# A change to a kernel

A Trainium2 kernel in raw Bass. Each change is traced through the code before it is run; then its result is given, and at the end why.

## The inputs

The reference program's inputs, by name, type and shape:

~~~text
x: float32 [100000, 128]
src: int32 [50000]
dst: int32 [50000]
edge_attr_16: float32 [50000, 16]
edge_weight: float32 [50000]
L0_gnn_lin_w: float32 [3, 128, 128]
L0_gnn_edge_w1: float32 [3, 16, 128]
L0_gnn_edge_b1: float32 [3, 128]
L0_gnn_edge_w2: float32 [3, 128, 128]
L0_gnn_edge_b2: float32 [3, 128]
L0_gnn_bias: float32 [3, 128]
L0_gnn_ln_w: float32 [3, 128]
L0_gnn_ln_b: float32 [3, 128]
L1_gnn_W: float32 [128, 128]
~~~

## The kernel

This version passes the check below. Parts that the changes do not touch are left out, as marked.

~~~python
import concourse.bass as bass
from concourse import mybir
from contextlib import ExitStack
N = 100000
E = 50000
D = 128
DE = 16
LAYERS = 3
P = 128
GT = 4
GROUPS = -(-E // (P * GT))
ITERS = GROUPS // 2
TILES = GROUPS * GT
EP = TILES * P
GE = GT * P
DUMP = N + 1
ROWS_OUT = DUMP + GE
SKIP = 2 * N
LN_EPS = 1e-5
FAR = 2.0 * EP
XP, CHUNKS = 125, GROUPS + 2
CR = N // (XP * CHUNKS)
assert XP * CHUNKS * CR == N
CW = CR * D
TQ = TILES // GT
STAGED_BEFORE = GROUPS * (2 + LAYERS) + 1
class Count:
    def __init__(self, sem, per=1, credit=None):
        self.sem, self.per = sem, per
        self.credit = 2 * per if credit is None else credit
    def done(self, n, k=None):
        return n * self.per + (self.credit + (self.per if k is None else k))
    def free(self, n):
        return n * self.per + (self.credit - self.per)
def gnn(nc, t):
    f32, i32 = mybir.dt.float32, mybir.dt.int32
    ALU, ACT = mybir.AluOpType, mybir.ActivationFunctionType
    ctx = ExitStack()
    with ctx:
        def sb(name, shape, dt=f32):
            return ctx.enter_context(nc.sbuf_tensor(name, shape, dt))
        def ps(name):
            return ctx.enter_context(nc.psum_tensor(name, [P, GE], f32))
        def sem(name):
            return ctx.enter_context(nc.semaphore(name))
# ... lines 46 to 74 left out
        src_a = sb("src_a", [P, TILES], i32)
# ... lines 76 to 89 left out
        before = sb("before", [P, GT * GE])
# ... lines 91 to 104 left out
        stage_idx = sb("stage_idx", [P, 2 * GT], i32)
        stage_idx2 = sb("stage_idx2", [P, 2 * GT], i32)
        stage_idx3 = sb("stage_idx3", [P, 2 * GT], i32)
        stage_row = sb("stage_row", [P, 2 * 2 * GT])
# ... lines 109 to 131 left out
        def sums(q, b, rows=P):
            return psU[q][b % 2][0:rows, (b // 2) * P:(b // 2 + 1) * P]
        def dram(name, shape, dt=f32):
            return nc.dram_tensor(name, shape, dt, kind="Internal").ap()
        node_tab = dram("node_tab", (N, 2))
# ... lines 137 to 165 left out
        own_in = [sem("own_in0"), sem("own_in1")]
        own_kept = Count(sem("own_kept"))
# ... lines 168 to 173 left out
        staged = sem("staged")
# ... lines 175 to 201 left out
        y_ready = Count(sem("y_ready"))
        act_done = Count(sem("act_done"))
        h_ready = Count(sem("h_ready"))
        x1_ready = Count(sem("x1_ready"))
# ... lines 206 to 213 left out
        eqs_ready = Count(sem("eqs_ready"))
        M_done = Count(sem("M_done"))
        m_ready = Count(sem("m_ready"))
        C_done = Count(sem("C_done"))
        c_ready = Count(sem("c_ready"))
        def G(l, i, q):
            return i * 2 + (GROUPS * l + q)
        def cut(buf, q, b, w=P):
            return buf[:, (q * GT + b) * w:(q * GT + b + 1) * w]
        def part(buf, q, w=GE):
            return buf[:, q * w:(q + 1) * w]
        def shift(i, q, d):
            if isinstance(i, int) and not 0 <= i * 2 + q + d < GROUPS:
                return None
            return i + (q + d) // 2, (q + d) % 2
        def bodies(engine, body):
            for i in range(-2, 1):
                body(i, None)
            with engine.Fori(1, ITERS - 2) as i:
                body(i, 1)
            for i in range(ITERS - 2, ITERS + 1):
                body(i, None)
        block = ctx.enter_context(nc.Block())
        @block.sync
        def _(sp):
            def load(dst, src):
                sp.dma_start(dst, src).then_inc(loaded, 16)
            load(dst_b[:, :], t["dst_b"])
            load(dst_b_prev[:, :], t["dst_b_prev"])
            load(dst_b_next[:, :], t["dst_b_next"])
            for k in range(3):
                load(pos_b[:, k * TILES:(k + 1) * TILES], t["pos_b"][k])
            load(ident[:, :], t["ident"])
            load(src_a[:, :], t["src_a"])
            load(dst_a[:, :], t["dst_a"])
            load(dst_a_prev[:, :], t["dst_a_prev"])
            load(dump_a[:, :], t["dump_a"])
            load(ew_a[:, :], t["ew_a"])
            load(before[:, :], t["before"])
            load(lin_w[:, :].rearrange("p (l d) -> p l d", l=LAYERS), t["lin_w"].rearrange("l p d -> p l d"))
            load(edge_w2[:, :].rearrange("p (l d) -> p l d", l=LAYERS), t["edge_w2"].rearrange("l p d -> p l d"))
# ... lines 255 to 257 left out
            load(ln_b[:, :], t["ln_b"].rearrange("(o l) d -> o (l d)", o=1).broadcast_to([P, LAYERS * D]))
            with nc.allow_non_contiguous_dma(reason="six columns"):
                load(ln_cols[:, 0:LAYERS], t["ln_w"].rearrange("l d -> d l"))
                load(ln_cols[:, LAYERS:2 * LAYERS], t["ln_b"].rearrange("l d -> d l"))
# ... lines 262 to 289 left out
            def load_x(c, q):
                sp.dma_start(part(xin, q, CW)[0:XP, :], xv[:, bass.ds(c * CW, CW)]).then_inc(x_in[q], 16)
            def store_based(c, q):
                sp.dma_start(ov[:, bass.ds(c * CW, CW)], part(xout, q, CW)[0:XP, :]).then_inc(base_out[q], 16)
            for q in range(2):
                load_x(q, q)
            with sp.Fori(0, ITERS) as i:
                for q in range(2):
# ... lines 298 to 300 left out
                    store_based(n, q)
                    sp.wait_ge(dup_done.sem, dup_done.free(n))
                    sp.dma_start(part(rows_src, q), t["src_row"][0:1, bass.ds(n * GE, GE)]
                                 .broadcast_to([P, GE])).then_inc(dup_rows[q], 16)
# ... lines 305 to 313 left out
            def load_attr(l, i, q):
                sp.wait_ge(R_done.sem, R_done.free(G(l, i, q)))
                sp.dma_start(part(attr, q), attr_d[:, bass.ds(i * (-2 * GE) + (GROUPS - 1 - q) * GE, GE)]
                             ).then_inc(attr_in[q], 16)
            def load_rows(l, i, q):
                at = i * (-2 * GE) + (GROUPS - 1 - q) * GE
                n = G(l, i, q)
                sp.wait_ge(eq_ready.sem, eq_ready.free(n))
                sp.dma_start(part(rows, q), t["dst_row"][0:1, bass.ds(at, GE)]
                             .broadcast_to([P, GE])).then_inc(rows_in[q], 16)
                sp.wait_ge(U_done.sem, U_done.free(n))
                sp.dma_start(part(rank3, q), rank3_d[:, bass.ds(at, GE)]).then_inc(rank3_in[q], 16)
            def x_dst_rows(i, q):
                return x_dst.rearrange("(c p) d -> p c d", p=P)[
                    :, bass.ds(i * (-2 * GT) + (GROUPS - 1 - q) * GT, GT), :]
            def x_dst_set(q):
                return part(xd, q).rearrange("p (b d) -> p b d", b=GT)
            def keep_x_dst(l, i, q):
                if l == LAYERS - 2:
                    sp.wait_ge(xd_in[q], i * (16 * GT) + 16 * GT)
                    sp.dma_start(x_dst_rows(i, q), x_dst_set(q)).then_inc(xd_stored[q], 16)
            def get_x_dst(l, i, q):
                if l == LAYERS - 1:
                    sp.wait_ge(x1_ready.sem, x1_ready.free(i * 2 + q))
                    sp.dma_start(x_dst_set(q), x_dst_rows(i, q)).then_inc(xd_loaded[q], 16)
            for l in range(LAYERS):
# ... lines 340 to 372 left out
            with sp.Fori(0, ITERS) as i:
                for q in range(2):
                    n = i * 2 + q
                    at = n * GE
                    sp.wait_ge(eqs_ready.sem, eqs_ready.free(n))
                    sp.wait_ge(M_done.sem, M_done.free(n))
                    sp.dma_start(part(rows, q), t["dst_row"][0:1, bass.ds(at, GE)]
                                 .broadcast_to([P, GE])).then_inc(v_loaded[q], 16)
# ... lines 381 to 386 left out
        def _(pool):
            steps = [0]
            def hold(s, value):
                if isinstance(value, int):
                    pool.wait_ge(s, value)
                    return
                r = pool.to_reg(value)
                pool.wait_ge(credits_, 1)
                pool.wait_ge(s, r)
            def peeled(body):
                body(0, True)
                with pool.Fori(1, ITERS) as i:
                    body(i, False)
            pool.memset(zeros[:, :], 0.0).then_inc(zeroed, 1)
            pool.memset(gat[:, :], 0.0)
            pool.memset(xd[:, :], 0.0)
            pool.memset(stage_row[:, :], 0.0)
            pool.memset(own[:, :], 0.0)
            pool.memset(carry[0:1, :], 0.0).then_inc(pool_step, 1)
            node_bound = pool.to_reg(N - 1)
            tab_bound = pool.to_reg(EP)
            out_bound = pool.to_reg(ROWS_OUT - 1)
# ... lines 409 to 412 left out
            def fill_node_tab(i, first):
                for q in range(2):
                    if not first:
                        hold(tab_free[q], i * (16 * GT))
                    pool.tensor_copy(part(stage_idx, q, GT), node_idx_b[:, bass.ds((i * 2 + q) * GT, GT)])
                    pool.tensor_copy(part(stage_row, q, 2 * GT),
                                     node_row_b[:, bass.ds((i * 2 + q) * (2 * GT), 2 * GT)]).then_inc(staged, 1)
                    hold(staged, i * 2 + (q + 1))
                    for b in range(GT):
                        pool.indirect_dma_start(
                            node_tab[:, :], bass.IndirectOffsetOnAxis(ap=cut(stage_idx, q, b, 1), axis=0),
                            cut(stage_row, q, b, 2), None, bounds_check=node_bound,
                            oob_is_err=False).then_inc(tab_free[q], 16)
            peeled(fill_node_tab)
            for q in range(2):
                pool.wait_ge(tab_free[q], 16 * GT * ITERS)
            pool.tensor_copy(part(stage_idx2, 0, GT), src_a[:, (GROUPS - 1) * GT:GROUPS * GT]).then_inc(staged, 1)
            hold(staged, 2 * ITERS + 1)
            steps[0] = 2 * ITERS + 1
            def fetch_own(q):
                for b in range(GT):
                    pool.indirect_dma_start(
                        cut(stage_row, q, b, 2), None, node_tab[:, :],
                        bass.IndirectOffsetOnAxis(ap=cut(stage_idx2, q, b, 1), axis=0),
                        bounds_check=node_bound, oob_is_err=False).then_inc(own_in[q], 16)
            fetch_own(0)
            for l in range(LAYERS):
                last = l == LAYERS - 1
                if l:
                    pool.wait_ge(srcs_ready, 1)
                    for q in range(2):
                        pool.wait_ge(stored[q], 16 + 16 * ITERS * l)
                if last:
                    for q in range(2):
                        pool.wait_ge(base_out[q], 16 * (CHUNKS // 2))
                    pool.wait_ge(edge_stored, 16 * 8)
                idx = src_a if l == 0 else src_row_idx
                table, bound = (t["x"], node_bound) if l == 0 else (h_tab[l - 1], tab_bound)
                def at(i, q):
                    return bass.ds(i * (-2 * GT) + (GROUPS - 1 - q) * GT, GT)
                def fetch(i, q, value):
                    read = T_done if l else g_ready
                    hold(read.sem, read.free(G(l, i, q)))
                    nx = shift(i, q, 1)
                    if l == 0 and nx:
                        hold(own_kept.sem, own_kept.free(nx[0] * 2 + nx[1]))
                        pool.tensor_copy(part(stage_idx2, nx[1], GT), src_a[:, at(*nx)])
                    if l == LAYERS - 2:
                        if shift(i, q, -2):
                            hold(xd_stored[q], i * 16)
                        pool.tensor_copy(part(stage_idx2, q, GT), dst_a[:, at(i, q)])
                    pool.tensor_copy(part(stage_idx, q, GT), idx[:, at(i, q)]).then_inc(staged, 1)
                    hold(staged, value)
                    for b in reversed(range(GT)):
                        pool.indirect_dma_start(
                            cut(gat, q, b), None, table[:, :],
                            bass.IndirectOffsetOnAxis(ap=cut(stage_idx, q, b, 1), axis=0),
                            bounds_check=bound, oob_is_err=False).then_inc(gathered[q], 16)
                    if l == 0 and nx:
                        fetch_own(nx[1])
                    if l == LAYERS - 2:
                        for b in range(GT):
                            pool.indirect_dma_start(
                                cut(xd, q, b), None, t["x"][:, :],
                                bass.IndirectOffsetOnAxis(ap=cut(stage_idx2, q, b, 1), axis=0),
                                bounds_check=node_bound, oob_is_err=False).then_inc(xd_in[q], 16)
                def send_x1(i, q, value):
                    hold(x1_ready.sem, x1_ready.done(i * 2 + q))
                    pool.tensor_copy(part(stage_idx3, q, GT), x1_idx[:, at(i, q)]).then_inc(staged, 1)
                    hold(staged, value)
                    for b in range(GT):
                        pool.indirect_dma_start(
                            out[:, :], bass.IndirectOffsetOnAxis(ap=cut(stage_idx3, q, b, 1), axis=0),
                            cut(x1, q, b), None, bounds_check=node_bound,
                            oob_is_err=False).then_inc(x1_out[q], 16)
                if not last:
                    for q in range(2):
                        fetch(0, q, steps[0] + q + 1)
                    with pool.Fori(1, ITERS - 1) as i:
                        for q in range(2):
                            fetch(i, q, i * 2 + (steps[0] + q + 1))
                    for q in range(2):
                        fetch(ITERS - 1, q, steps[0] + GROUPS - 1 + q)
                    steps[0] += GROUPS
                    continue
                for n in range(5):
                    fetch(n // 2, n % 2, steps[0] + n + 1)
                fetch(2, 1, steps[0] + 6)
                send_x1(0, 0, steps[0] + 7)
                steps[0] += 7
                with pool.Fori(3, ITERS) as i:
                    value = i * 4 + (steps[0] - 12)
                    fetch(i, 0, value + 1)
                    send_x1(i - 3, 1, value + 2)
# ... lines 507 to 516 left out
            for j in range(GT):
                pool.indirect_dma_start(
                    first_v[:, j * D:(j + 1) * D], None, v_tab[:, :],
                    bass.IndirectOffsetOnAxis(ap=first_idx[:, j:j + 1], axis=0),
                    bounds_check=tab_bound, oob_is_err=False).then_inc(firsts_in, 16)
            assert steps[0] == STAGED_BEFORE, steps[0]
            def stage_add(n, q):
                pool.tensor_copy(part(stage_idx, q, GT), add_idx[:, bass.ds(n * GT, GT)]).then_inc(staged, 1)
            def add_message(i, q, next_too=True):
                n = i * 2 + q
# ... lines 527 to 530 left out
                for b in range(GT):
                    pool.indirect_dma_start(
                        out[:, :], bass.IndirectOffsetOnAxis(ap=cut(stage_idx, q, b, 1), axis=0),
                        cut(ho, q, b), None, bounds_check=out_bound,
                        oob_is_err=True, compute_op=ALU.add).then_inc(added, 16)
                if next_too:
                    stage_add(n + 1, 1 - q)
# ... lines 538 to 544 left out
            add_message(ITERS - 1, 1, False)
            pool.wait_ge(added, 16 * GT * GROUPS)
        @block.vector
        def _(dve):
            v = nc.vector
            chain = [0]
            def link(ins):
                chain[0] += 1
                ins.then_inc(dve_step, 1)
                dve.wait_ge(dve_step, chain[0])
            for c in (sum_var, sum_root, row_var, row_root, own_kept, x_based, dup_done, normed, g_ready, T_done, hT_ready, R_done, rT_ready,
                      Z_done, zr_ready, z_ready, eq_ready, U_done, carried, stat_done, U_free, y_ready, act_done, h_ready,
# ... lines 557 to 630 left out
            def add_base(q):
                xi, xo = (part(buf, q, CW)[0:XP, :].rearrange("p (r d) -> p r d", d=D) for buf in (xin, xout))
                bb = base[0:XP, :].rearrange("p (o d) -> p o d", o=1).broadcast_to([XP, CR, D])
                v.tensor_tensor(xo, xi, bb, ALU.add).then_inc(x_based.sem, 1)
# ... lines 635 to 637 left out
            with dve.Fori(0, ITERS) as i:
                for q in range(2):
# ... lines 640 to 650 left out
                    add_base(q)
            dve.wait_ge(dup_done.sem, dup_done.done(GROUPS - 1))
            v.tensor_tensor(tmp_a[:, :], src_f[:, :], dump_a[:, :], ALU.subtract)
            link(v.tensor_scalar(earlier[:, :], earlier[:, :], 0.0, None, ALU.is_equal))
# ... lines 655 to 657 left out
            for l in range(LAYERS):
                first, last = l == 0, l == LAYERS - 1
                LW = slice(l * D, (l + 1) * D)
                K = (14, 8, 16)[l]
                turn = [None, 0, 0]
                def mark(ins):
                    if turn[0] is None:
                        chain[0] += 1
                        value = chain[0]
                    else:
                        turn[2] += 1
                        value = turn[0] * K + (chain[0] - turn[1] * K + turn[2])
                    ins.then_inc(dve_step, 1)
                    return value
                def after(value, alone=False):
                    settle(dve_step, value, alone)
                def step(ins, alone=False):
                    after(mark(ins), alone)
                def settle(s, value, alone=True):
                    if alone and not isinstance(value, int):
                        value = dve.to_reg(value)
                        dve.wait_ge(credits_, 1)
                    dve.wait_ge(s, value)
                def mvs(q):
                    return part(mv, q, 2 * GT).rearrange("p (b k) -> p b k", k=2)
                def scs(q):
                    return part(sc, q, 2 * GT).rearrange("p (b k) -> p b k", k=2)
                def scalars(i, q, c):
                    return cols[:, bass.ds(i * (-8 * GT) + (GROUPS - 1 - q) * (4 * GT), 4 * GT)].rearrange(
                        "p (b k) -> p b k", k=4)[:, :, c]
                def col(buf, q, b, c, w):
                    at = (q * GT + b) * w + c
                    return buf[:, at:at + 1]
                def row_stats(buf, q):
                    for b in range(GT):
                        ins = v.bn_stats(rstats[:, 6 * b:6 * b + 6], cut(buf, q, b))
                    return mark(ins)
                def row_vars(q, value):
                    after(value, alone=True)
                    r = part(rmv, q, 2 * GT).rearrange("p (b k) -> p b k", k=2)
                    for b in range(GT):
                        ins = v.bn_aggr(r[:, b, :], rstats[:, 6 * b:6 * b + 6])
                    ins.then_inc(row_var.sem, 1)
                def row_scales(q, at, done, extra):
                    r = part(rmv, q, 2 * GT).rearrange("p (b k) -> p b k", k=2)
                    s2 = part(rsc, q, 2 * GT).rearrange("p (b k) -> p b k", k=2)
                    dve.wait_ge(row_root.sem, row_root.done(at))
                    step(v.reciprocal(s2[:, :, 0], s2[:, :, 0]))
                    if extra is not None:
                        dve.wait_ge(own_in[q], extra)
                        own_dis = part(stage_row, q, 2 * GT).rearrange("p (b k) -> p b k", k=2)[:, :, 1]
                        step(v.tensor_tensor(s2[:, :, 0], s2[:, :, 0], own_dis, ALU.mult))
                    v.scalar_tensor_tensor(s2[:, :, 1], r[:, :, 0], -1.0, s2[:, :, 0],
                                           ALU.mult, ALU.mult).then_inc(done.sem, 1)
                def norm_stats(i, q):
                    dve.wait_ge(g_ready.sem, g_ready.free(G(l, i, q)))
                    dve.wait_ge(gathered[q], i * (16 * GT) + 16 * GT)
                    return row_stats(gat, q)
                def columns(i, q):
                    return mark(v.tensor_copy(part(stage_cols, q, 4 * GT),
                                              cols[:, bass.ds(i * (-8 * GT) + (GROUPS - 1 - q) * (4 * GT), 4 * GT)]))
                def equal(i, q, bs):
                    n = G(l, i, q)
                    if bs[0] == GT - 1:
                        dve.wait_ge(rows_in[q], i * 16 + (16 * (ITERS * l + 1)))
                        dve.wait_ge(U_done.sem, U_done.free(n))
                    for b in bs:
                        ins = v.tensor_scalar(cut(eq, q, b), cut(rows, q, b), col(stage_cols, q, b, 0, 4),
                                              None, ALU.is_equal)
                    if bs[-1] == 0:
                        ins.then_inc(eq_ready.sem, 1)
                def join(i, q):
                    n = G(l, i, q)
                    dve.wait_ge(zr_ready.sem, zr_ready.done(G(l - 1, i, q)))
                    for b in reversed(range(GT)):
                        zb = z[:, b * P:(b + 1) * P]
                        ins = v.scalar_tensor_tensor(cut(z2, q, b), psH[:, b * P:(b + 1) * P],
                                                     col(stage_cols, q, b, 3, 4), zb, ALU.mult, ALU.add)
                    ins.then_inc(z_ready.sem, 1)
                def take(i, q, s):
                    b = GT - 1 - s
                    dve.wait_ge(U_done.sem, U_done.done(G(l, i, q), s + 1))
                    v.tensor_copy(carry[0:1, LW], sums(q, b, 1)).then_inc(carried.sem, 1)
                    v.bn_stats(stats[:, 6 * b:6 * b + 6], sums(q, b)).then_inc(stat_done.sem, 1)
                def sum_vars(i, q):
                    n = G(l, i, q)
                    settle(stat_done.sem, stat_done.done(n))
                    for b in range(GT):
                        ins = v.bn_aggr(mvs(q)[:, b, :], stats[:, 6 * b:6 * b + 6])
                    step(ins)
                    dve.wait_ge(act_done.sem, act_done.free(n))
                    v.tensor_tensor(scs(q)[:, :, 0], mvs(q)[:, :, 1], scalars(i, q, 2), ALU.mult
                                    ).then_inc(sum_var.sem, 1)
                def scale1(i, q):
                    dve.wait_ge(sum_root.sem, sum_root.done(G(l, i, q)))
                    return mark(v.reciprocal(scs(q)[:, :, 0], scs(q)[:, :, 0]))
                def scale2(i, q):
                    return mark(v.tensor_tensor(scs(q)[:, :, 0], scs(q)[:, :, 0], scalars(i, q, 1), ALU.mult))
                def scale3(i, q):
                    v.scalar_tensor_tensor(scs(q)[:, :, 1], mvs(q)[:, :, 0], -1.0, scs(q)[:, :, 0],
                                           ALU.mult, ALU.mult).then_inc(y_ready.sem, 1)
                def centred(i, q):
                    for b in range(GT):
                        ins = v.scalar_tensor_tensor(cut(y, q, b), sums(q, b), col(mv, q, b, 0, 2),
                                                     ln_w[:, LW], ALU.subtract, ALU.mult)
                    ins.then_inc(U_free.sem, 1)
                def affine(i, q):
                    dve.wait_ge(U_free.sem, U_free.done(i * 2 + q))
                    for b in range(GT):
                        ins = v.scalar_tensor_tensor(cut(y, q, b), cut(y, q, b), col(sc, q, b, 0, 2),
                                                     ln_b[:, LW], ALU.mult, ALU.add)
                    return mark(ins)
                def make_x1(i, q):
                    dve.wait_ge(xd_loaded[q], i * 16 + 16)
                    if shift(i, q, -2):
                        dve.wait_ge(x1_out[q], i * (16 * GT))
                    dve.wait_ge(zz_ready.sem, zz_ready.free(i * 2 + q))
                    return mark(v.scalar_tensor_tensor(part(x1, q), part(y, q), 0.0, part(xd, q), ALU.max, ALU.add))
                def one(i, q):
                    this, before, nx, rows3 = (shift(i, q, d) for d in (0, -1, 1, 3))
                    rows3 = rows3 if first else None
                    if nx:
                        value = columns(*nx)
                    if before:
                        value = scale1(*before)
                    if this:
                        take(*this, 0)
                    if before or nx:
                        after(value)
                    if before:
                        value = scale2(*before)
                    if nx:
                        equal(*nx, (3, 2))
                    if before:
                        after(value)
                        if last:
                            centred(*before)
                        else:
                            scale3(*before)
                    if this:
                        take(*this, 1)
                    if nx:
                        equal(*nx, (1, 0))
                    if last and before:
                        y_value = affine(*before)
                    if this:
                        take(*this, 2)
                    if rows3:
                        r_value = norm_stats(*rows3)
                    if nx and not first:
                        join(*nx)
                    if last and before:
                        after(y_value)
                        x_value = make_x1(*before)
                    if this:
                        take(*this, 3)
                    if last and before:
                        after(x_value, alone=True)
                        r_value = row_stats(x1, before[1])
                    if this:
                        sum_vars(*this)
                    if rows3:
                        row_vars(rows3[1], r_value)
                        row_scales(rows3[1], G(l, *rows3), normed, rows3[0] * (16 * GT) + 16 * GT)
                    if last and before:
                        row_vars(before[1], r_value)
                        row_scales(before[1], before[0] * 2 + (GROUPS + before[1]), x1_ready, None)
                def body(i, lo):
                    turn[:] = [i, lo, 0] if lo is not None else [None, 0, 0]
                    for q in range(2):
                        one(i, q)
                    if lo is not None:
                        assert turn[2] == K, (l, turn[2])
                        chain[0] += K * (ITERS - 3)
                bodies(dve, body)
                if first:
                    dve.wait_ge(own_kept.sem, own_kept.done(GROUPS - 1))
                    ow = own[:, :].rearrange("p (c k) -> p c k", k=2)
                    link(v.tensor_copy(src_row_idx[:, :], ow[:, :, 0]))
                    link(v.tensor_copy(cc[:, :, 3], ow[:, :, 1]))
                    v.engine_nop().then_inc(srcs_ready, 1)
            start = chain[0]
            with dve.Fori(0, ITERS) as i:
                for q in range(2):
                    n = i * 2 + q
                    dve.wait_ge(m_ready.sem, m_ready.free(n))
                    v.tensor_copy(part(stage_cols, q, 4 * GT),
                                  cols_out[:, bass.ds(n * (4 * GT), 4 * GT)]).then_inc(dve_step, 1)
                    dve.wait_ge(dve_step, n + (start + 1))
                    dve.wait_ge(v_loaded[q], i * 48 + 48)
                    dve.wait_ge(C_done.sem, C_done.free(n))
                    for b in range(GT):
                        c0 = (q * GT + b) * 4
                        v.tensor_scalar(cut(eq, q, b), cut(rows, q, b), stage_cols[:, c0:c0 + 1],
                                        stage_cols[:, c0 + 1:c0 + 2], ALU.is_equal, ALU.mult)
                        ins = v.tensor_scalar(cut(same_src, q, b, GE), part(rows_src, q),
                                              stage_cols[:, c0 + 2:c0 + 3], None, ALU.is_equal)
                    ins.then_inc(eqs_ready.sem, 1)
        @block.scalar
        def _(act):
# ... lines 858 to 864 left out
            def roots(done, to, var, q):
                s = part(to, q, 2 * GT).rearrange("p (b k) -> p b k", k=2)[:, :, 0]
                a.activation(s, var, ACT.Sqrt, bias=eps[:, :]).then_inc(done.sem, 1)
            def second(buf, q, c):
                return part(buf, q, 2 * GT).rearrange("p (b k) -> p b k", k=2)[:, :, c]
            for l in range(LAYERS):
                first, last = l == 0, l == LAYERS - 1
                table = v_tab if last else h_tab[l]
                def norm_root(i, q):
                    act.wait_ge(row_var.sem, row_var.done(G(l, i, q)))
                    roots(row_root, rsc, second(rmv, q, 1), q)
                def norm(i, q):
                    act.wait_ge(normed.sem, normed.done(G(l, i, q)))
                    act.wait_ge(T_done.sem, T_done.free(G(l, i, q)))
                    for b in range(GT):
                        c = (q * GT + b) * 2
                        ins = a.activation(cut(x_normed, q, b), cut(gat, q, b), ACT.Relu,
                                           bias=rsc[:, c + 1:c + 2], scale=rsc[:, c:c + 1])
                    ins.then_inc(g_ready.sem, 1)
                    act.wait_ge(own_in[q], i * (16 * GT) + 16 * GT)
                    a.copy(own[:, bass.ds(i * (-4 * GT) + (GROUPS - 1 - q) * (2 * GT), 2 * GT)],
                           part(stage_row, q, 2 * GT)).then_inc(own_kept.sem, 1)
                def turned(i, q):
                    act.wait_ge(T_done.sem, T_done.done(G(l, i, q)))
                    if first:
                        a.copy(part(hT, q), psT[:, :]).then_inc(hT_ready.sem, 1)
                    else:
                        a.activation(part(hT, q), psT[:, :], ACT.Relu, bias=ln_cols[:, LAYERS + l - 1:LAYERS + l],
                                     scale=ln_cols[:, l - 1:l]).then_inc(hT_ready.sem, 1)
                def mlp(i, q):
                    act.wait_ge(R_done.sem, R_done.done(G(l, i, q)))
                    a.activation(part(rT, q), psR[:, :], ACT.Relu).then_inc(rT_ready.sem, 1)
                def keep_z(i, q):
                    n = G(l, i, q)
                    act.wait_ge(Z_done.sem, Z_done.done(n))
                    if first:
                        act.wait_ge(U_done.sem, U_done.free(n))
                        a.copy(part(z2, q), psZ[:, :]).then_inc(z_ready.sem, 1)
                    else:
                        act.wait_ge(z_ready.sem, z_ready.done(n) - 1)
                        a.copy(z[:, :], psZ[:, :]).then_inc(zr_ready.sem, 1)
                def store(i, q):
                    act.wait_ge(act_done.sem, act_done.done(G(l, i, q)))
                    act.dma_start(
                        table[1:EP + 1, :].rearrange("(c p) d -> p c d", p=P)[
                            :, bass.ds(i * (-2 * GT) + (GROUPS - 1 - q) * GT, GT), :],
                        part(ho, q).rearrange("p (b d) -> p b d", b=GT)).then_inc(stored[q], 16)
                def sum_roots(i, q):
                    act.wait_ge(sum_var.sem, sum_var.done(G(l, i, q)))
                    roots(sum_root, sc, second(sc, q, 0), q)
                def keep_normed(i, q):
                    act.wait_ge(y_ready.sem, y_ready.done(G(l, i, q)))
                    act.wait_ge(stored[q], i * 16 + (16 + 16 * ITERS * l))
                    for b in range(GT):
                        c = (q * GT + b) * 2
                        ins = a.activation(cut(ho, q, b), sums(q, b), ACT.Identity,
                                           bias=sc[:, c + 1:c + 2], scale=sc[:, c:c + 1])
                    ins.then_inc(act_done.sem, 1)
                    store(i, q)
                def x1_root(i, q):
                    act.wait_ge(row_var.sem, row_var.done(i * 2 + (GROUPS + q)))
                    roots(row_root, rsc, second(rmv, q, 1), q)
                def x1_norm(i, q):
                    act.wait_ge(x1_ready.sem, x1_ready.done(i * 2 + q))
                    act.wait_ge(T2_done.sem, T2_done.free(i * 2 + q))
                    for b in range(GT):
                        c = (q * GT + b) * 2
                        ins = a.activation(cut(zz, q, b), cut(x1, q, b), ACT.Relu,
                                           bias=rsc[:, c + 1:c + 2], scale=rsc[:, c:c + 1])
                    ins.then_inc(zz_ready.sem, 1)
                def turned_x1(i, q):
                    act.wait_ge(T2_done.sem, T2_done.done(i * 2 + q))
                    a.copy(zT[:, :], psT[:, :]).then_inc(zT_ready.sem, 1)
                def keep_v(i, q):
                    act.wait_ge(V_done.sem, V_done.done(i * 2 + q))
                    act.wait_ge(stored[q], i * 16 + (16 + 16 * ITERS * l))
                    a.copy(part(ho, q), psR[:, :]).then_inc(act_done.sem, 1)
                    store(i, q)
                def one(i, q):
                    this, before, before2, nx, nx2, rows3 = (shift(i, q, d) for d in (0, -1, -2, 1, 2, 3))
                    rows3 = rows3 if first else None
                    if before and not last:
                        keep_normed(*before)
                    if before2 and last:
                        turned_x1(*before2)
                    if nx:
                        keep_z(*nx)
                    if before2 and last:
                        keep_v(*before2)
                    if nx2:
                        turned(*nx2)
                        mlp(*nx2)
                    if this:
                        sum_roots(*this)
                    if rows3:
                        norm_root(*rows3)
                        norm(*rows3)
                    if last and before:
                        x1_root(*before)
                        x1_norm(*before)
                def body(i, lo):
                    for q in range(2):
                        one(i, q)
                bodies(act, body)
            for q in range(2):
                act.wait_ge(stored[q], 16 + 16 * ITERS * LAYERS)
            with act.Fori(0, ITERS) as i:
                for q in range(2):
                    n = i * 2 + q
                    act.wait_ge(M_done.sem, M_done.done(n))
                    for b in range(GT):
                        c = (q * GT + b) * 4 + 3
                        ins = a.activation(z[:, b * P:(b + 1) * P], psZ[:, b * P:(b + 1) * P], ACT.Copy,
                                           scale=stage_cols[:, c:c + 1])
                    ins.then_inc(m_ready.sem, 1)
                    act.wait_ge(C_done.sem, C_done.done(n))
                    act.wait_ge(staged, n + (STAGED_BEFORE + 1))
                    a.copy(part(ho, q), psT[:, :]).then_inc(c_ready.sem, 1)
        @block.tensor
        def _(pe):
            T = nc.tensor
# ... lines 986 to 999 left out
            for l in range(LAYERS):
                first, last = l == 0, l == LAYERS - 1
                LW = slice(l * D, (l + 1) * D)
                def turn(i, q):
                    n = G(l, i, q)
                    if first:
                        pe.wait_ge(g_ready.sem, g_ready.done(n))
                    else:
                        pe.wait_ge(gathered[q], i * (16 * GT) + (16 * GT * (ITERS * l + 1)))
                    pe.wait_ge(hT_ready.sem, hT_ready.done(n) - 1)
                    for b in range(GT):
                        ins = T.transpose(psT[:, b * P:(b + 1) * P], cut(x_normed if first else gat, q, b), ident[:, :])
                    ins.then_inc(T_done.sem, 1)
                def mlp(i, q):
                    n = G(l, i, q)
                    pe.wait_ge(rT_ready.sem, rT_ready.done(n) - 1)
                    held = i * 16 + (16 * (ITERS * l + 1))
                    held = held if isinstance(held, int) else pe.to_reg(held)
                    pe.wait_ge(credits_, 1)
                    pe.wait_ge(attr_in[q], held)
                    T.matmul(psR[:, :], edge_w1[:, LW], part(attr, q), start=True, stop=True).then_inc(R_done.sem, 1)
                def per_edge(i, q, bs):
                    n = G(l, i, q)
                    if bs[0] == GT - 1:
                        pe.wait_ge(hT_ready.sem, hT_ready.done(n))
                        pe.wait_ge(rT_ready.sem, rT_ready.done(n))
                        pe.wait_ge(z_ready.sem, z_ready.done(n) - 1)
                        if not first:
                            pe.wait_ge(zr_ready.sem, zr_ready.done(G(l - 1, i, q)) - 1)
                    for b in bs:
                        zb = psZ[:, b * P:(b + 1) * P]
                        hb = zb if first else psH[:, b * P:(b + 1) * P]
                        T.matmul(hb, cut(hT, q, b), lin_w[:, LW], start=True, stop=not first)
                        ins = T.matmul(zb, cut(rT, q, b), edge_w2[:, LW], start=not first, stop=True)
                    if bs[-1] == 0:
                        ins.then_inc(Z_done.sem, 1)
                def tile_sum(i, q, s):
                    n, b = G(l, i, q), GT - 1 - s
                    if s == 0:
                        pe.wait_ge(z_ready.sem, z_ready.done(n))
                        pe.wait_ge(eq_ready.sem, eq_ready.done(n))
                        pe.wait_ge(rank3_in[q], i * 16 + (16 * (ITERS * l + 1)))
                        if last:
                            pe.wait_ge(U_free.sem, U_free.free(i * 2 + q))
                        else:
                            pe.wait_ge(act_done.sem, act_done.free(n))
                    if s >= 2:
                        pe.wait_ge(stat_done.sem, stat_done.done(n, s - 1))
                    T.matmul(sums(q, b), cut(eq, q, b), cut(z2, q, b), start=True, stop=False)
                def tile_carry(i, q, s):
                    n, b = G(l, i, q), GT - 1 - s
                    value = carried.done(n, s)
                    value = value if isinstance(value, int) else pe.to_reg(value)
                    pe.wait_ge(credits_, 1)
                    pe.wait_ge(carried.sem, value)
                    T.matmul(sums(q, b), rank3[:, (q * GT + b) * P:(q * GT + b + 1) * P], carry[:, LW],
                             start=False, stop=True).then_inc(U_done.sem, 1)
                def turn_x1(i, q):
                    pe.wait_ge(zz_ready.sem, zz_ready.done(i * 2 + q))
                    for b in range(GT):
                        ins = T.transpose(psT[:, b * P:(b + 1) * P], cut(zz, q, b), ident[:, :])
                    ins.then_inc(T2_done.sem, 1)
                def make_v(i, q):
                    pe.wait_ge(zT_ready.sem, zT_ready.done(i * 2 + q))
                    pe.wait_ge(act_done.sem, act_done.done(G(l, i, q)) - 1)
                    for b in range(GT):
                        ins = T.matmul(psR[:, b * P:(b + 1) * P], zT[:, b * P:(b + 1) * P], out_w[:, :],
                                       start=True, stop=True)
                    ins.then_inc(V_done.sem, 1)
                def one(i, q):
                    this, before2, nx, nx2 = (shift(i, q, d) for d in (0, -2, 1, 2))
                    before2 = before2 if last else None
                    if this:
                        tile_sum(*this, 0)
                        tile_carry(*this, 0)
                        tile_sum(*this, 1)
                    if before2:
                        if nx:
                            pe.wait_ge(hT_ready.sem, hT_ready.done(G(l, *nx)))
                        turn_x1(*before2)
                    if nx:
                        per_edge(*nx, (3, 2))
                    if this:
                        tile_carry(*this, 1)
                        tile_sum(*this, 2)
                    if nx:
                        per_edge(*nx, (1, 0))
                    if before2:
                        make_v(*before2)
                    if this:
                        tile_carry(*this, 2)
                        tile_sum(*this, 3)
                    if nx2:
                        turn(*nx2)
                        if before2:
                            pe.wait_ge(act_done.sem, act_done.done(G(l, *before2)))
                        mlp(*nx2)
                    if this:
                        tile_carry(*this, 3)
                def body(i, lo):
                    for q in range(2):
                        one(i, q)
                bodies(pe, body)
            with pe.Fori(0, ITERS) as i:
                for q in range(2):
                    n = i * 2 + q
                    pe.wait_ge(v_loaded[q], i * 48 + 48)
                    pe.wait_ge(eqs_ready.sem, eqs_ready.done(n))
                    pe.wait_ge(m_ready.sem, m_ready.done(n) - 1)
                    for b in range(GT):
                        ins = T.matmul(psZ[:, b * P:(b + 1) * P], cut(eq, q, b), cut(v_in, q, b), start=True, stop=True)
                    ins.then_inc(M_done.sem, 1)
                    pe.wait_ge(m_ready.sem, m_ready.done(n))
                    pe.wait_ge(c_ready.sem, c_ready.done(n) - 1)
                    for b in range(GT):
                        for k in range(GT):
                            s0 = (q * GT + k) * GE + b * P
                            ins = T.matmul(psT[:, b * P:(b + 1) * P], same_src[:, s0:s0 + P],
                                           z[:, k * P:(k + 1) * P], start=(k == 0), stop=(k == GT - 1))
                    ins.then_inc(C_done.sem, 1)
def kernel(x, src, dst, edge_attr_16, edge_weight, L0_gnn_lin_w, L0_gnn_edge_w1, L0_gnn_edge_b1, L0_gnn_edge_w2,
           L0_gnn_edge_b2, L0_gnn_bias, L0_gnn_ln_w, L0_gnn_ln_b, L1_gnn_W):
    import numpy as np
    import concourse.bacc as bacc
    from concourse import mybir as mb
    from concourse.bass_utils import run_bass_kernel_spmd
    def padded(a, fill):
        return np.concatenate([a, np.full((EP - E,) + a.shape[1:], fill, a.dtype)])
    def lay_a(a):
        return np.ascontiguousarray(a.reshape(TILES, P).T)
    def lay_b(a):
        return np.ascontiguousarray(a.reshape(P, TILES))
# ... lines 1132 to 1134 left out
    prev, after = np.concatenate([none, dst_p[:-1]]), np.concatenate([dst_p[1:], none])
# ... lines 1136 to 1138 left out
    before = (c[None, None, :] < (c.reshape(GT, P).T)[:, :, None]).astype(np.float32).reshape(P, GT * GE)
    arrays = {
# ... lines 1141 to 1143 left out
        "dump_a": lay_a(np.tile(np.arange(GE, dtype=np.float32) + DUMP, GROUPS)),
# ... lines 1145 to 1156 left out
    t = {k: nc.dram_tensor(f"in_{k}", a.shape, mb.dt.from_np(a.dtype), kind="ExternalInput").ap()
         for k, a in arrays.items()}
    t["out"] = nc.dram_tensor("out", (ROWS_OUT, D), mb.dt.float32, kind="ExternalOutput").ap()
# ... lines 1160 to 1163 left out
~~~

## The check

Each version is built for the chip and then run in the instruction-level simulator with its race detector on. The run must end, and the outputs must be finite and agree with the reference within bounds. A version can fail by a data race, a semaphore race, a deadlock, NaN or inf, wrong values, a read of memory that it has not written, or a refusal by the build. The simulator fills memory that was never written with NaN and refuses most reads of bytes that still belong to an earlier tile. The race detector takes semaphore waits and drains, with what follows from them, as order. Queue order serves between TensorE's matmuls and transposes, except in the row-tile case below; on another engine it does not order a compute instruction's write after an earlier compute instruction's read, whatever the distance. It also counts as data races, when nothing orders them, two engines on one PSUM bank and 32-partition quadrant, reads included; two matmuls from different row tiles of one tiling mode into one bank and quadrant; and two Pool instructions in which different Q7 cores both read or both write the same 16 partitions, the cores being counted from each operand's start partition. A wait on an engine's compute instruction covers its earlier compute instructions. Most reads of SBUF or PSUM bytes last written under another tensor's name are refused, padding included.

## Change 1, to the kernel above

~~~diff
--- before.py
+++ after.py
@@ -23,7 +23,7 @@
 assert XP * CHUNKS * CR == N
 CW = CR * D
 TQ = TILES // GT
-STAGED_BEFORE = GROUPS * (2 + LAYERS) + 1
+STAGED_BEFORE = GROUPS * (2 + LAYERS)
 class Count:
     def __init__(self, sem, per=1, credit=None):
         self.sem, self.per = sem, per
@@ -226,12 +226,13 @@
             if isinstance(i, int) and not 0 <= i * 2 + q + d < GROUPS:
                 return None
             return i + (q + d) // 2, (q + d) % 2
-        def bodies(engine, body):
-            for i in range(-2, 1):
+        def bodies(engine, body, last):
+            lo = 2 if last else 1
+            for i in range(-2, lo):
                 body(i, None)
-            with engine.Fori(1, ITERS - 2) as i:
-                body(i, 1)
-            for i in range(ITERS - 2, ITERS + 1):
+            with engine.Fori(lo, ITERS - 2) as i:
+                body(i, lo)
+            for i in range(ITERS - 2, ITERS + lo):
                 body(i, None)
         block = ctx.enter_context(nc.Block())
         @block.sync
@@ -426,16 +427,7 @@
             peeled(fill_node_tab)
             for q in range(2):
                 pool.wait_ge(tab_free[q], 16 * GT * ITERS)
-            pool.tensor_copy(part(stage_idx2, 0, GT), src_a[:, (GROUPS - 1) * GT:GROUPS * GT]).then_inc(staged, 1)
-            hold(staged, 2 * ITERS + 1)
-            steps[0] = 2 * ITERS + 1
-            def fetch_own(q):
-                for b in range(GT):
-                    pool.indirect_dma_start(
-                        cut(stage_row, q, b, 2), None, node_tab[:, :],
-                        bass.IndirectOffsetOnAxis(ap=cut(stage_idx2, q, b, 1), axis=0),
-                        bounds_check=node_bound, oob_is_err=False).then_inc(own_in[q], 16)
-            fetch_own(0)
+            steps[0] = 2 * ITERS
             for l in range(LAYERS):
                 last = l == LAYERS - 1
                 if l:
@@ -453,10 +445,8 @@
                 def fetch(i, q, value):
                     read = T_done if l else g_ready
                     hold(read.sem, read.free(G(l, i, q)))
-                    nx = shift(i, q, 1)
-                    if l == 0 and nx:
-                        hold(own_kept.sem, own_kept.free(nx[0] * 2 + nx[1]))
-                        pool.tensor_copy(part(stage_idx2, nx[1], GT), src_a[:, at(*nx)])
+                    if l == 0:
+                        hold(own_kept.sem, own_kept.free(i * 2 + q))
                     if l == LAYERS - 2:
                         if shift(i, q, -2):
                             hold(xd_stored[q], i * 16)
@@ -468,8 +458,12 @@
                             cut(gat, q, b), None, table[:, :],
                             bass.IndirectOffsetOnAxis(ap=cut(stage_idx, q, b, 1), axis=0),
                             bounds_check=bound, oob_is_err=False).then_inc(gathered[q], 16)
-                    if l == 0 and nx:
-                        fetch_own(nx[1])
+                    if l == 0:
+                        for b in range(GT):
+                            pool.indirect_dma_start(
+                                cut(stage_row, q, b, 2), None, node_tab[:, :],
+                                bass.IndirectOffsetOnAxis(ap=cut(stage_idx, q, b, 1), axis=0),
+                                bounds_check=node_bound, oob_is_err=False).then_inc(own_in[q], 16)
                     if l == LAYERS - 2:
                         for b in range(GT):
                             pool.indirect_dma_start(
@@ -745,7 +739,8 @@
                     for b in range(GT):
                         ins = v.bn_aggr(mvs(q)[:, b, :], stats[:, 6 * b:6 * b + 6])
                     step(ins)
-                    dve.wait_ge(act_done.sem, act_done.free(n))
+                    if not last:
+                        dve.wait_ge(act_done.sem, act_done.free(n))
                     v.tensor_tensor(scs(q)[:, :, 0], mvs(q)[:, :, 1], scalars(i, q, 2), ALU.mult
                                     ).then_inc(sum_var.sem, 1)
                 def scale1(i, q):
@@ -828,8 +823,10 @@
                         one(i, q)
                     if lo is not None:
                         assert turn[2] == K, (l, turn[2])
-                        chain[0] += K * (ITERS - 3)
-                bodies(dve, body)
+                        chain[0] += K * (ITERS - 2 - lo)
+                if last:
+                    dve.wait_ge(act_done.sem, act_done.done(GROUPS * l - 1))
+                bodies(dve, body, last)
                 if first:
                     dve.wait_ge(own_kept.sem, own_kept.done(GROUPS - 1))
                     ow = own[:, :].rearrange("p (c k) -> p c k", k=2)
@@ -941,16 +938,16 @@
                     a.copy(part(ho, q), psR[:, :]).then_inc(act_done.sem, 1)
                     store(i, q)
                 def one(i, q):
-                    this, before, before2, nx, nx2, rows3 = (shift(i, q, d) for d in (0, -1, -2, 1, 2, 3))
+                    this, before, before3, nx, nx2, rows3 = (shift(i, q, d) for d in (0, -1, -3, 1, 2, 3))
                     rows3 = rows3 if first else None
                     if before and not last:
                         keep_normed(*before)
-                    if before2 and last:
-                        turned_x1(*before2)
+                    if before3 and last:
+                        turned_x1(*before3)
                     if nx:
                         keep_z(*nx)
-                    if before2 and last:
-                        keep_v(*before2)
+                    if before3 and last:
+                        keep_v(*before3)
                     if nx2:
                         turned(*nx2)
                         mlp(*nx2)
@@ -965,7 +962,7 @@
                 def body(i, lo):
                     for q in range(2):
                         one(i, q)
-                bodies(act, body)
+                bodies(act, body, last)
             for q in range(2):
                 act.wait_ge(stored[q], 16 + 16 * ITERS * LAYERS)
             with act.Fori(0, ITERS) as i:
@@ -1067,16 +1064,16 @@
                                        start=True, stop=True)
                     ins.then_inc(V_done.sem, 1)
                 def one(i, q):
-                    this, before2, nx, nx2 = (shift(i, q, d) for d in (0, -2, 1, 2))
-                    before2 = before2 if last else None
+                    this, before3, nx, nx2 = (shift(i, q, d) for d in (0, -3, 1, 2))
+                    before3 = before3 if last else None
                     if this:
                         tile_sum(*this, 0)
                         tile_carry(*this, 0)
                         tile_sum(*this, 1)
-                    if before2:
+                    if before3:
                         if nx:
                             pe.wait_ge(hT_ready.sem, hT_ready.done(G(l, *nx)))
-                        turn_x1(*before2)
+                        turn_x1(*before3)
                     if nx:
                         per_edge(*nx, (3, 2))
                     if this:
@@ -1084,22 +1081,22 @@
                         tile_sum(*this, 2)
                     if nx:
                         per_edge(*nx, (1, 0))
-                    if before2:
-                        make_v(*before2)
+                    if before3:
+                        make_v(*before3)
                     if this:
                         tile_carry(*this, 2)
                         tile_sum(*this, 3)
                     if nx2:
                         turn(*nx2)
-                        if before2:
-                            pe.wait_ge(act_done.sem, act_done.done(G(l, *before2)))
+                        if before3:
+                            pe.wait_ge(act_done.sem, act_done.done(G(l, *before3)))
                         mlp(*nx2)
                     if this:
                         tile_carry(*this, 3)
                 def body(i, lo):
                     for q in range(2):
                         one(i, q)
-                bodies(pe, body)
+                bodies(pe, body, last)
             with pe.Fori(0, ITERS) as i:
                 for q in range(2):
                     n = i * 2 + q
~~~

### Trace

1. The diff, in order.
- `STAGED_BEFORE` drops by 1.
- `bodies` gains `last`; `lo` is 2 for the last layer, else 1.
- Pool: the preliminary `stage_idx2` copy and `fetch_own` go. `fetch` at l == 0 now gathers `node_tab` into `stage_row` through `stage_idx`, for its own group (`own_in`, `own_kept`).
- DVE: `sum_vars` skips its `act_done` wait in the last layer; one `act_done` wait precedes that layer; `chain` grows by `K * (ITERS - 2 - lo)`.
- ACT and PE: `turned_x1`, `keep_v`, `turn_x1`, `make_v` move from distance -2 to -3 (`psT`, `psR`, `zz`, `zT`, `ho`).

2. Numbers. GROUPS = 98, ITERS = 49. A `Count` with `per` 1 begins with credit 2, so `done(n)` = n+3 and `free(n)` = n+1, which is `done(n-2)`.

3. Does `staged` still add up? `fill_node_tab` gives 98, l = 0 reaches 196, l = 1 reaches 294. In the last layer, 6 fetches and 1 send give 301. In the loop, i = 3 has `value` = 12+289 = 301; its 46 trips of 4 reach 485. 98 fetches are then issued and 93 sends, leaving 5 sends for the partly omitted tail: 490. That is 98*5, the new constant, so ACT's `n + (STAGED_BEFORE + 1)` starts at 491, the first `stage_add`. The rest of `add_message` is omitted; it sees the same constant.

4. Are the `node_tab` rows and indices right? `stage_idx` holds `idx[:, at(i, q)]` with `idx = src_a`, and `hold(staged, value)` precedes both sets of DMAs. `own` is written at the same group's place, `i * (-4 * GT) + (GROUPS - 1 - q) * (2 * GT)`. `own_in[q]` rises 64 per group, as `i * (16 * GT) + 16 * GT` expects. The table itself is complete: `pool.wait_ge(tab_free[q], 16 * GT * ITERS)` remains before the layers.

5. Could `stage_idx` be overwritten while an own-fetch DMA still reads it? Fetch n first holds `own_kept.free(n)`, that is, ACT's copy for n-2 is done. ACT had waited for the full `own_in[q]` of n-2, so its four DMAs had landed. The Trainium skill on DMA says that only the full count means landed, and here it is the full 64 with no later DMA on that semaphore in flight. At l = 1 the `srcs_ready` wait follows `own_kept.done(97)`. Layer 0's first write follows the `tab_free` waits.

6. Could the DMA overwrite `stage_row` under a reader? In layer 0 its readers are DVE's `own_dis` multiply and ACT's `a.copy`. ACT waits for `normed.done(n-2)`, set after the stepped multiply, and `own_kept` comes from the copy. Both precede fetch n's hold. Groups 0 and 1 need 1 and 2, which the credit supplies. No circle arises: n's data needs only n-2's consumption. `stage_idx2` is now first written at l = 1 from `dst_a`, before the staged increment and its DMA use.

7. Loop bounds. For the last layer, trips -2..1 are peeled, the loop runs i = 2..46, and 47..50 are peeled. At i = 2, q = 0, distance -3 gives (0, 1), group 1; at q = 1 it gives (1, 0), group 2. The final group 97 is reached at step 100, i = 50, q = 0. In the loop, the store's tile start is -8i+400 for q = 0, so 384 at i = 2: in bounds. Step 101 has nothing to do. The other layers keep their old ranges.

8. Do `dve_step` values hold? K = 16 in the last layer: eight marks for each q (columns, scale1, scale2, affine, x1, its statistics, the variance step, the reciprocal). `value = turn[0] * K + (chain[0] - turn[1] * K + turn[2])` at i = 2 gives chain plus the local mark. The loop has 45 trips and `ITERS - 2 - lo` = 45. For lo = 1, 46 trips, also 46.

9. Does the removed `act_done` wait expose `sc`? In the last layer ACT runs no `keep_normed`; `sc` is read by `sum_roots` and by DVE's scaling and `affine`. DVE waits for `sum_root.done` in `scale1`, and `after(y_value)` waits for `affine` of n-1 inside step n before `sum_vars(n)`; n-2's use is older still. At the layer's edge, the final `keep_normed` calls of l = 1 read `sc`, and the new wait `act_done.done(195)` = 198 covers them.

10. Can that new wait hang? ACT's step 98 of l = 1 needs `y_ready` for group 195, which DVE issued in its own step 98 before the wait, and older stores. Nothing there needs DVE's layer 2.

11. Other buffers that the old wait may have ordered. `rsc` and `x1`: `make_x1(n)` waits `zz_ready.free(n)`, so `x1_norm(n-2)` is finished before `x1` and then `rsc` change; `x1_out` covers the Pool DMA. `mv` and `y` are covered by `U_free` and `after(x_value)`. `psU` reuse is held by `U_free.free`, set by `centred`.

12. `zz` has two slots; does lag 3 fit? `x1_norm(m-1)` ends ACT's step m and needs `T2_done.done(m-3)`. PE issues `turn_x1(m-3)` in step m, and ACT's `turned_x1(m-3)` has already waited for it. PE needs `zz_ready(m-3)`, from ACT's step m-2. For m = 4: `x1_norm(3)` overwrites slot 1 after `turn_x1(1)`. It fits exactly.

13. `psT` bank: in PE step m, `turn_x1(m-3)` follows `hT_ready.done(m+1)`, so the previous `turn`'s reader is finished. `turn(m+2)` comes after `make_v(m-3)`, which waited for `zT_ready.done(m-3)`, so the other reader is finished too. At m = 97 there is no nx, but `hT_ready` for 97 was awaited at m = 96, and `zT_ready(93)` as well. At m = 100 the last `make_v` likewise waits, before the output phase reuses `psT`.

14. `psR` bank: `make_v(m-3)` follows `per_edge(m+1)`'s `rT_ready.done` and waits for `act_done` of m-4. `mlp(m+2)` waits for `act_done` of m-3. Steps 0 to 2 have no before3, and `rT_ready.done(n) - 1` serves. For m > 96 only `make_v` uses the bank. `zT` is single; `turned_x1(n)` follows `keep_v(n-1)`, which waited for `V_done(n-1)`.

15. Deadlock across step m? ACT: `turned_x1(m-3)`, `keep_z(m+1)`, `keep_v(m-3)`, then `turned`/`mlp(m+2)`. PE issues the matching `turn_x1`, `per_edge`, `make_v`, `turn`, `mlp` in that order. DVE's `join(m+1)` needs only `keep_z(m+1)`, and `make_x1(m-1)` needs `x1_norm(m-3)`, ACT step m-2. `keep_v(m-3)` needs no later DVE work. With the old wait kept, `sum_vars(m)` would need `keep_v(m-2)` of step m+1; its removal is what opens that circle. Pool's `send_x1` still follows `x1_ready`, whose place in DVE's steps is unchanged. SP's omitted lines cannot be traced, but the printed helpers wait on counters with the same pace.

16. Weighing. No fault was found. The riskiest accesses are `zz` slot reuse at lag 3, closed by `T2_done.free`, and the `stage_row`/`stage_idx` reuse, closed by `hold(own_kept.sem, own_kept.free(i * 2 + q))`. The forecast is a pass, with a remainder for the omitted SP and Pool lines.

Verdict before the run: it passes the check (chance of passing: 88 in 100).

### Result

The version passed the check.

## Why change 1 passed

A near version deadlocked:

~~~text
DeadlockException: Deadlock detected!
simulate(): machine quiescent with 43 timeline(s) still parked — deadlock:
  core 0 I-2553: parked on SemWait { wait: SyncWait { sync_type: semaphore, id: 173, ant_name: Some("act_done"), wait_mode: sem_ge_imm, wait_value: Some(199), wait_reg: None }, receive_overhead_ns: 7 }
  core 0 I-3824: parked on SemWait { wait: SyncWait { sync_type: semaphore, id: 154, ant_name: Some("sum_var"), wait_mode: sem_ge_imm, wait_value: Some(201), wait_reg: None }, receive_overhead_ns: 8 }
[cut]
~~~

From that version to this one:

~~~diff
--- before.py
+++ after.py
@@ -740,5 +740,6 @@
                         ins = v.bn_aggr(mvs(q)[:, b, :], stats[:, 6 * b:6 * b + 6])
                     step(ins)
-                    dve.wait_ge(act_done.sem, act_done.free(n))
+                    if not last:
+                        dve.wait_ge(act_done.sem, act_done.free(n))
                     v.tensor_tensor(scs(q)[:, :, 0], mvs(q)[:, :, 1], scalars(i, q, 2), ALU.mult
                                     ).then_inc(sum_var.sem, 1)
@@ -824,4 +825,6 @@
                         assert turn[2] == K, (l, turn[2])
                         chain[0] += K * (ITERS - 2 - lo)
+                if last:
+                    dve.wait_ge(act_done.sem, act_done.done(GROUPS * l - 1))
                 bodies(dve, body, last)
                 if first:
~~~

The easiest place to break was `sum_vars`, once `keep_v` moved from distance -2 to -3. The near version kept `dve.wait_ge(act_done.sem, act_done.free(n))` in every layer.

Its message fits group 2 of the last layer. There n = 98*2+2 = 198, so `free` is 199, which needs group 0's `keep_v`. At lag 3 that call sits in ACT's step 3. ACT's step 2, which comes earlier, contains `sum_roots`, which waits for `sum_var` 198+3 = 201, the increment behind DVE's wait. Both parked values match. Attributing 199 to DVE and 201 to ACT comes from the code, since the message names no engine. At lag 2, `keep_v(0)` preceded `sum_roots` in ACT's step 2, so the old wait could be met.

`if not last:` removes the edge. It can go because last-layer ACT runs no `keep_normed`: `sc` is then read by `sum_roots`, awaited in `scale1`, by DVE's scaling, awaited by `after(value)`, and by `affine`, awaited by `after(y_value)`. Layer 1's final `keep_normed` calls still read `sc`, and the wait on `act_done.done(GROUPS * l - 1)`, 195+3 = 198, covers them.

The deciding rule is from the code: an in-order engine must not wait for work queued behind what awaits an increment that the engine issues only after that wait.

The trace in hindsight. The forecast was right. Step 15 decided it: it saw that the old wait in `sum_vars(m)` would need `keep_v(m-2)` from step m+1, the circle that the near version's message shows at 199 and 201. Steps 9 and 10 showed that dropping the wait leaves `sc` safe and that the new wait for 198 can be met. Step 3 leaned on the partly omitted tail for its last 5 sends, and step 15 left the SP lines untraced. The pass settles both doubts for the simulator; no run shows a chip.

To carry over. When a pipelined stage is moved one step later, list every counter wait that its completion meets and check on each engine whether the awaited work now stands behind something that needs the waiter. Before dropping such a wait, name the readers it protected, those at the boundary with the preceding layer included.
